# A change to a kernel

A Trainium2 kernel in raw Bass. Each change is traced through the code before it is run; then its result is given, and at the end why.

## The inputs

From the reference program:

~~~python
kernel_name = 'mk_xattn_ffn_d2_seqx_r8_06e880'
~~~

The reference program's inputs, by name, type and shape:

~~~text
x: float32 [4, 256, 256]
ctx_1024: float32 [4, 256, 128]
L0_xattn_in_proj_w: float32 [256, 128]
L0_xattn_conv_w: float32 [256, 4]
L0_xattn_conv_b: float32 [256]
L0_xattn_x_proj_w: float32 [40, 256]
L0_xattn_dt_proj_w: float32 [256, 8]
L0_xattn_dt_proj_b: float32 [256]
L0_xattn_A_log: float32 [256, 16]
L0_xattn_D: float32 [256]
L0_ffn_w1: float32 [1024, 256]
L0_ffn_g1: float32 [256]
L0_ffn_w2: float32 [256, 1024]
L0_ffn_g2: float32 [1024]
L1_xattn_Wq: float32 [128, 128]
L1_xattn_bq: float32 [128]
L1_xattn_Wk: float32 [128, 128]
L1_xattn_bk: float32 [128]
L1_ffn_w_gate: float32 [256, 64]
L1_ffn_w13: float32 [64, 256, 192]
L1_ffn_w2: float32 [64, 96, 256]
~~~

## The kernel

This version passes the check below. Parts that the changes do not touch are left out, as marked.

~~~python
from contextlib import ExitStack
import concourse.bass as bass
from concourse import mybir
ALU = mybir.AluOpType
ACT = mybir.ActivationFunctionType
F32 = mybir.dt.float32
BF16 = mybir.dt.bfloat16
F16 = mybir.dt.float16
I32 = mybir.dt.int32
U32 = mybir.dt.uint32
AX = mybir.AxisListType.X
P = 128
ROUND = 12582912.0
class Steps:
    def __init__(self, engine, sem):
        self.engine, self.sem, self.n = engine, sem, 0
    def add(self, ins):
        self.n += 1
        ins.then_inc(self.sem, 1)
        return self.n
    def wait(self, n=None):
        self.engine.wait_ge(self.sem, self.n if n is None else n)
    def link(self, ins):
        self.add(ins)
        self.wait()
def mamba_ffn_attention_moe(nc, a, out, xln_dram, y_dram):
    B, L, DM = a["x"].shape
    DC = a["ctx_1024"].shape[2]
    DI = a["L0_xattn_in_proj_w"].shape[0]
    NH = DI // P
    DS = a["L0_xattn_A_log"].shape[1]
    TAPS = a["L0_xattn_conv_w"].shape[1]
    DR = a["L0_xattn_dt_proj_w"].shape[1]
    FF = a["L0_ffn_w1"].shape[0]
    E, H, I2 = a["L1_ffn_w13"].shape
    I = I2 // 2
    K = 8
    T = B * L
    NT = T // P
    LT = L // P
    KH = H // P
    FK = FF // P
    MT = T * K // P + E
    STEPS = NH * DS
    UNROLL = 12
    with ExitStack() as ctx:
        def sb(name, shape, dt=F32):
            return ctx.enter_context(nc.sbuf_tensor(name, shape, dt))
        def sem(name):
            return ctx.enter_context(nc.semaphore(name))
        EC = 4
        LATE = 20
# ... lines 53 to 56 left out
        area = sb("area", [P, 6400])
        xt = sb("xt", [P, NT, DM])
        ctxT = sb("ctxT", [P, T])
# ... lines 60 to 67 left out
        wgate = sb("wgate", [P, KH, E])
        small = sb("small", [P, 620])
        ps = ctx.enter_context(nc.psum_tensor("ps", [P, 8, 512], F32))
        def bank(i, n=1):
            return ps[:, i:i + n, :].rearrange("p a c -> p (a c)")
        def part(t, at, n, dt=F32):
            v = t[:, at:at + n]
            return v if dt == F32 else v.bitcast(dt)
# ... lines 76 to 95 left out
        mv = small[:, 48:64].rearrange("p (t s) -> p t s", t=NT)
        rstd, nbias = small[:, 64:72], small[:, 72:80]
# ... lines 98 to 103 left out
        t8 = [small[:, 512 + 8 * i:520 + 8 * i] for i in range(13)]
# ... lines 105 to 108 left out
        wT = w2qT[:, 0:1024].bitcast(F32)
        qT = late[:, 6144:7168]
        kT = ctxT
        loaded = {n: sem("loaded_" + n) for n in ("ctx", "proj", "vectors", "x", "ffn", "g2", "w13", "w2e")}
        names = ("consts ctxT_ps ctxT wT_ps wT dtxT_ps dtxT xin_ps xin conv u_ready qk_ps qk bc_ps bc_hi bc dpre_ps xabs relu eneg lnp delta_ready "
                 "du_ready z_ready bmat b_copied cmat dA dbu scan hc ysum y_ready yT_ps x1 "
                 "energy att_max att_exp att_norm attT_ps attT wabs wtot wmean_ready wquant wqT_ps wqT "
                 "dve_chain act_chain pool_chain stats sq stored_out "
                 "ffn_var ffn_std ffn_scale xn q1 q1T_ps q1T h_ps h_relu h_sq h_ss hg r2_var r2_std q2 q2T_ps q2T o_ps x2 "
                 "at_var at_std at_norm at_ln at_lnT_ps at_lnT at_ps x3 ro_var ro_std ro_norm ro_ln ro_lnT_ps ro_lnT ro_consts "
                 "logits logit_shift logit_exp mask rank counts te te_ps te_row onehots onehots_read idx_ps idx xln_stored "
                 "m_T m_gT m_h m_silu m_act m_aT m_actT m_y_ps m_y out_tile").split()
        s = {n: sem(n) for n in names}
        gathered = [sem(f"gathered{r}") for r in range(UNROLL)]
        stored = [sem(f"stored{r}") for r in range(UNROLL // 3)]
        picked = [sem(f"picked{t}") for t in range(NT)]
        r_buf = [part(big, 1024 * i, 1024) for i in range(2)]
        h_buf = [part(big, 2048 + 1024 * i, 1024) for i in range(2)]
        hg_buf = [part(big, 4096 + 1024 * i, 1024) for i in range(2)]
# ... lines 128 to 133 left out
        w2T = w2qT.rearrange("p (k d) -> p k d", k=FK)
        ln = part(area, 0, 2048).rearrange("p (t d) -> p t d", t=NT)
        lnT = part(area, 2048, 2048).rearrange("p (t k c) -> p t k c", t=NT, k=KH)
        wdense = part(area, 5248, 512).rearrange("p (t e) -> p t e", t=NT)
        key = part(area, 5760, 512).rearrange("p (t e) -> p t e", t=NT)
        probs = g2[:, 0:512].rearrange("p (t e) -> p t e", t=NT)
        rest = g2[:, 512:1024].rearrange("p (t e) -> p t e", t=NT)
        mask = ctxT[:, 0:256].bitcast(BF16).rearrange("p (t e) -> p t e", t=NT)
        iota = ctxT[:, 256:320].bitcast(F16)
        RING = 4
        hot_r = [ctxT[:, 320 + 64 * i:384 + 64 * i].bitcast(F16) for i in range(RING)]
        hot_i = [ctxT[:, 576 + 64 * i:640 + 64 * i].bitcast(F16) for i in range(RING)]
        before = ctxT[:, 832:896].bitcast(BF16)
        onesb = ctxT[:, 896:960].bitcast(BF16)
        idx = g1[:, 0:128].bitcast(U32)
        slot = g1[:, 128:192].bitcast(U32)
        slot8 = g1[:, 192:256]
        ntile, tend, base = small[:, 176:240], small[:, 240:304], small[:, 304:368]
        te_row = wgate[0:1, :, :].rearrange("p k e -> p (k e)").bitcast(I32)
        icol, rcol = ctxT[:, 960:1024], stat.rearrange("p t s -> p (t s)")
        g_buf = [part(area, 256 * i, 256) for i in range(UNROLL)]
# ... lines 155 to 160 left out
        def first_free(i, ring):
            return not isinstance(i, int) or i >= ring
        def skewed(engine, parts):
            first = 5
            loops = (MT - 2 - first) // UNROLL
            def body(j):
                for lag, part_ in parts:
                    i = j + lag
                    if 0 <= i < MT:
                        part_(i, i % UNROLL, i // UNROLL)
            for j in range(-2, first):
                body(j)
            with engine.Fori(0, loops) as q:
                for c in range(UNROLL):
                    for lag, part_ in parts:
                        i0 = first + c + lag
                        part_(q * UNROLL + i0, i0 % UNROLL, q + i0 // UNROLL)
            for j in range(first + loops * UNROLL, MT + 1):
                body(j)
        block = ctx.enter_context(nc.Block())
        @block.sync
        def _(sp):
# ... lines 183 to 188 left out
            ):
                sp.dma_start(dst, src).then_inc(loaded["proj"], 16)
            sp.dma_start(xt[:], a["x"].rearrange("b (h p) d -> p (b h) d", p=P)).then_inc(loaded["x"], 16)
            for dst, src in (
                (w1_raw.rearrange("p (j c) -> p j c", j=FK), a["L0_ffn_w1"].rearrange("(j p) c -> p j c", p=P)),
# ... lines 194 to 198 left out
            def load_w13(e):
                sp.dma_start(w13e[:, e:e + EC, :, :].rearrange("p e k d -> p (e k) d"), a["L1_ffn_w13"][e:e + EC].rearrange("e (k p) d -> p (e k) d", p=P)
                             ).then_inc(loaded["w13"], 16)
# ... lines 202 to 206 left out
            for e in range(0, E, 16):
                sp.dma_start(w2e[:, e:e + 16, :], a["L1_ffn_w2"][e:e + 16].rearrange("e p d -> p e d")).then_inc(loaded["w2e"], 16)
            sp.wait_ge(s["x3"], NT)
            for e in range(E - LATE, E, EC):
                load_w13(e)
            sp.wait_ge(s["ro_ln"], NT)
            sp.dma_start(xln_dram.rearrange("(t p) d -> p t d", p=P), ln).then_inc(s["xln_stored"], 16)
            def store(i, n, turn):
                sp.wait_ge(s["m_y"], i + 1)
                sp.dma_start(y_dram[bass.ds(i * P, P), :], y_buf[n % 4]).then_inc(stored[n % 4], 16)
            skewed(sp, [(-1, store)])
            for t in range(NT):
                sp.wait_ge(s["out_tile"], t + 1)
                sp.dma_start(out.rearrange("b (h p) d -> p (b h) d", p=P)[:, t, :], xt[:, t, :]).then_inc(s["stored_out"], 16)
            sp.wait_ge(s["stored_out"], 16 * NT)
        @block.gpsimd
        def _(pool):
# ... lines 224 to 228 left out
            st.add(pool.memset(xin[:, :, :, 0:TAPS - 1], 0.0))
            st.wait()
            st.link(pool.affine_select(out=ident[:], in_=ident[:], compare_op=ALU.not_equal, fill=1.0, base=0, pattern=[[-1, P]], channel_multiplier=1))
            st.link(pool.affine_select(out=identb[:], in_=identb[:], compare_op=ALU.not_equal, fill=1.0, base=0, pattern=[[-1, P]], channel_multiplier=1))
# ... lines 233 to 267 left out
        def _(v):
            st = Steps(v, s["dve_chain"])
# ... lines 270 to 287 left out
            for c in range(2):
                for k in range(TAPS):
                    for h in range(NH):
# ... lines 291 to 297 left out
                        else:
                            st.wait(prev[h])
                            ins = v.scalar_tensor_tensor(out=cv, in0=src, scalar=w, in1=cv, op0=ALU.mult, op1=ALU.add)
                        if k == TAPS - 1:
# ... lines 302 to 306 left out
                if c == 0:
                    v.wait_ge(s["sq"], 1)
                    st.link(v.reciprocal(rstd, rstd))
                    v.scalar_tensor_tensor(out=nbias, in0=mv[:, :, 0], scalar=-1.0, in1=rstd, op0=ALU.mult, op1=ALU.mult).then_inc(s["stats"], 1)
                    v.wait_ge(s["wtot"], 1)
                    st.link(v.tensor_scalar(wmean, ps[:, 3, 0:2], 1.0 / (FF * DM), 1e-5, ALU.mult, ALU.max))
                    v.reciprocal(wscale, wmean).then_inc(s["wmean_ready"], 1)
            def halves(t, c):
                return t[:, :, 512 * c:512 * c + 512]
            bc, r1 = bank(0, 2)[0:96, :], lb[5][0:96, :]
            def split_bc():
                v.wait_ge(s["bc_hi"], 1)
                st.link(v.tensor_tensor(r1, bc, bcs, ALU.subtract))
                st.add(v.tensor_copy(bcs[32:64, :], r1[32:64, :]))
                st.link(v.tensor_copy(bcs[64:96, :], r1[64:96, :]))
                v.tensor_tensor(bcs[64:96, :], r1[64:96, :], bcs[64:96, :], ALU.subtract).then_inc(s["bc"], 1)
            for c in range(2):
                v.wait_ge(s["eneg"], c + 1)
# ... lines 325 to 338 left out
            for i in range(2):
                st.add(v.memset(lb[i].rearrange("p (b l) -> p b l", b=B)[:, :, 0:1], 0.0))
            st.wait()
            for n in range(STEPS):
                h, i = n // DS, n % 2
# ... lines 344 to 348 left out
                if n >= 2:
                    v.wait_ge(s["ysum"], n - 1)
                v.tensor_tensor(lb[6 + i], bank(2, 2), lb[4 + i], ALU.mult).then_inc(s["hc"], 1)
                if n < NT:
                    v.wait_ge(s["energy"], n + 1)
                    v.tensor_reduce(nmax[:, n:n + 1], ps[:, 6, 0:L], AX, ALU.max, negate=True).then_inc(s["att_max"], 1)
                if 1 <= n <= NT:
                    v.wait_ge(s["att_exp"], n)
                    st.link(v.reciprocal(arec[:, n - 1:n], asum[:, n - 1:n]))
                    v.tensor_scalar(ex[:, (n - 1) % 2, :], ex[:, (n - 1) % 2, :], arec[:, n - 1:n], None, ALU.mult).then_inc(s["att_norm"], 1)
                if n % DS == DS - 1:
                    v.wait_ge(s["ysum"], n + 1)
# ... lines 361 to 364 left out
            def take_stats(sem_, need, t):
                v.wait_ge(sem_, need)
                bn[t] = st.add(v.bn_stats(stat[:, t, :], xt[:, t, :]))
            def variance(c, a1, a2, var):
                for t in range(NT)[c]:
                    st.wait(bn[t])
                    last_ = st.add(v.bn_aggr(mv[:, t, :], stat[:, t, :]))
                st.wait(last_)
                v.tensor_scalar(rstd[:, c], mv[:, c, 1], a1, a2, ALU.mult, ALU.add).then_inc(s[var], 1)
            def norm(c, std, n, done_):
                v.wait_ge(s[std], n)
                st.link(v.reciprocal(rstd[:, c], rstd[:, c]))
                v.scalar_tensor_tensor(out=nbias[:, c], in0=mv[:, c, 0], scalar=-1.0, in1=rstd[:, c], op0=ALU.mult, op1=ALU.mult).then_inc(s[done_], 1)
            for q in range(NT // 2 + 1):
                if q < NT // 2:
                    v.wait_ge(s["yT_ps"], q + 1)
                    v.tensor_tensor(xt[:, 2 * q:2 * q + 2, :].rearrange("p t c -> p (t c)"), bank(q),
                                    xt[:, 2 * q:2 * q + 2, :].rearrange("p t c -> p (t c)"), ALU.add).then_inc(s["x1"], 1)
                if q >= 1:
                    for t in (2 * q - 2, 2 * q - 1):
                        take_stats(s["x1"], q, t)
            HALF = NT // 2
# ... lines 387 to 389 left out
            for g, c in enumerate(tiles):
                for t in range(NT)[c]:
                    st.add(v.scalar_tensor_tensor(out=xn[:, t, :], in0=xt[:, t, :], scalar=mv[:, t, 0:1], in1=g1[:], op0=ALU.subtract, op1=ALU.mult))
                st.wait()
                st.link(v.tensor_reduce(amax[:, c], xn[:, c, :], AX, ALU.max, apply_absolute_value=True))
                if g == 0:
# ... lines 396 to 400 left out
                st.link(v.tensor_scalar(qs[:, c], qs[:, c], 127.0, None, ALU.mult))
                v.tensor_tensor(f[:, c], qs[:, c], rstd[:, c], ALU.mult).then_inc(s["ffn_scale"], 1)
                st.add(v.tensor_scalar(oscale[:, c], amax[:, c], 1.0 / 127.0, wmean[:, 0:1], ALU.mult, ALU.mult))
            for g, c in enumerate(tiles):
                v.wait_ge(s["xn"], HALF * (g + 1))
                v.tensor_scalar(q1[:, c, :], xn[:, c, :], ROUND, -ROUND, ALU.add, ALU.add).then_inc(s["q1"], 1)
            for g in range(2):
                v.wait_ge(s["q1T_ps"], g + 1)
                if g == 1:
                    st.wait()
                v.tensor_scalar(q1T[:, :, 512 * g:512 * g + 512].rearrange("p k (t c) -> p t k c", t=4),
                                bank(6 + g).bitcast(BF16).rearrange("p (t k c) -> p t k c", t=4, k=KH), -128.0, 127.0, ALU.max, ALU.min).then_inc(s["q1T"], 1)
            def ffn_quant(t):
                c = slice(t, t + 1)
                v.wait_ge(s["r2_std"], t + 1)
                st.link(v.reciprocal(t8[5][:, c], t8[5][:, c]))
                st.link(v.tensor_scalar(t8[6][:, c], t8[6][:, c], t8[5][:, c], 1e-5, ALU.mult, ALU.max))
                st.link(v.reciprocal(t8[7][:, c], t8[6][:, c]))
                st.link(v.tensor_scalar(t8[7][:, c], t8[7][:, c], 127.0, t8[5][:, c], ALU.mult, ALU.mult))
                st.add(v.tensor_scalar(hg_buf[t % 2], hg_buf[t % 2], t8[7][:, c], ROUND, ALU.mult, ALU.add))
                st.link(v.tensor_scalar(t8[8][:, c], t8[6][:, c], 1.0 / 127.0, wmean[:, 1:2], ALU.mult, ALU.mult))
                if t >= 2:
                    v.wait_ge(s["q2T_ps"], t - 1)
                v.tensor_scalar(q2_buf[t % 2], hg_buf[t % 2], -ROUND, 127.0, ALU.add, ALU.min).then_inc(s["q2"], 1)
            def ffn_max(t):
                v.wait_ge(s["hg"], t + 1)
                st.add(v.tensor_reduce(t8[6][:, t:t + 1], hg_buf[t % 2], AX, ALU.max, apply_absolute_value=True))
            def ffn_var(t):
                v.wait_ge(s["h_ss"], t + 1)
                v.tensor_scalar(t8[5][:, t:t + 1], t8[5][:, t:t + 1], 1.0 / FF, 1e-6, ALU.mult, ALU.add).then_inc(s["r2_var"], 1)
            def ffn_add(t):
                v.wait_ge(s["o_ps"], t + 1)
                st.wait()
                v.scalar_tensor_tensor(out=xt[:, t, :], in0=ps[:, 6 + t % 2, 0:DM], scalar=t8[8][:, t:t + 1], in1=xt[:, t, :], op0=ALU.mult, op1=ALU.add).then_inc(s["x2"], 1)
            def ffn_stats(t):
                take_stats(s["x2"], t + 1, t)
                if t % HALF == HALF - 1:
                    variance(tiles[t // HALF], 1.0, 1e-5, "at_var")
            for j in range(NT + 5):
                for off, part_ in ((-1, ffn_quant), (0, ffn_max), (0, ffn_var), (-4, ffn_add), (-5, ffn_stats)):
                    if 0 <= j + off < NT:
                        part_(j + off)
                if j - 5 == HALF:
                    norm(tiles[0], "at_std", 1, "at_norm")
            norm(tiles[1], "at_std", 2, "at_norm")
            for t in range(NT + 1):
                if t < NT:
                    v.wait_ge(s["at_ps"], t + 1)
                    v.tensor_tensor(xt[:, t, :], ps[:, 4 + t % 4, 0:L], xt[:, t, :], ALU.add).then_inc(s["x3"], 1)
                if t >= 1:
                    take_stats(s["x3"], t, t - 1)
                if t == HALF:
                    variance(tiles[0], 1.0, 1e-5, "ro_var")
            norm(tiles[0], "ro_std", 1, "ro_norm")
            variance(tiles[1], 1.0, 1e-5, "ro_var")
            norm(tiles[1], "ro_std", 2, "ro_norm")
            v.wait_ge(s["logits"], 1)
            logits = bank(4).rearrange("p (t e) -> p t e", t=NT)
            st.link(v.tensor_reduce(t8[1], logits, AX, ALU.max))
            v.tensor_tensor(probs, logits, t8[1].unsqueeze(2).broadcast_to([P, NT, E]), ALU.subtract).then_inc(s["logit_shift"], 1)
            v.wait_ge(s["logit_exp"], 1)
            st.link(v.tensor_reduce(t8[2], probs, AX, ALU.add))
            st.link(v.reciprocal(t8[2], t8[2]))
            st.link(v.tensor_tensor(probs, probs, t8[2].unsqueeze(2).broadcast_to([P, NT, E]), ALU.mult))
            for t in range(NT):
                st.link(v.max(out=slot8[:, K * t:K * t + K], in_=probs[:, t, :]))
                st.link(v.match_replace(rest[:, t, :], slot8[:, K * t:K * t + K], probs[:, t, :], -1.0))
            v.tensor_scalar(mask, rest, 0.0, None, ALU.is_lt).then_inc(s["mask"], 1)
            st.link(v.tensor_reduce(t8[3], slot8.rearrange("p (t k) -> p t k", t=NT), AX, ALU.add))
            st.link(v.reciprocal(t8[3], t8[3]))
            v.wait_ge(s["mask"], 1)
            st.link(v.tensor_tensor(wdense, probs, mask, ALU.mult))
            st.link(v.tensor_tensor(wdense, wdense, t8[3].unsqueeze(2).broadcast_to([P, NT, E]), ALU.mult))
            v.wait_ge(s["counts"], 1)
            st.link(v.tensor_scalar(ntile, ps[:, 6, 0:E], 1.0 / P, 0.5 - 0.5 / P, ALU.mult, ALU.add))
            st.link(v.tensor_scalar(ntile, ntile, ROUND, -ROUND, ALU.add, ALU.add))
            st.link(v.tensor_tensor_scan(tend, ones[:, 0:E], ntile, 0.0, ALU.mult, ALU.add))
            st.link(v.tensor_scalar(rest[:, 0, :], tend, t8[0][:, 0:1], None, ALU.is_le))
            st.link(v.tensor_reduce(t8[4][:, 0:1], rest[:, 0, :], AX, ALU.add))
            v.tensor_scalar(t8[4][:, 0:1], t8[4][:, 0:1], float(E - 1), None, ALU.min).then_inc(s["te"], 1)
            st.link(v.tensor_tensor(base, tend, ntile, ALU.subtract))
            st.link(v.tensor_scalar(base, base, float(P), 1.0, ALU.mult, ALU.add))
            v.wait_ge(s["rank"], 1)
            st.link(v.tensor_tensor(key, bank(5).rearrange("p (t e) -> p t e", t=NT), base.unsqueeze(1).broadcast_to([P, NT, E]), ALU.add))
            st.link(v.tensor_tensor(key, key, mask, ALU.mult))
            for t in range(NT):
                st.add(v.max(out=slot8[:, K * t:K * t + K], in_=key[:, t, :]))
            st.wait()
            s0 = rest[:, 1, :]
            st.link(v.tensor_scalar(s0, slot8, -1.0, None, ALU.add))
            st.add(v.tensor_copy(slot, s0))
            st.link(v.tensor_scalar(icol, s0, 1.0 / P, -(0.5 - 0.5 / P), ALU.mult, ALU.add))
            st.link(v.tensor_scalar(icol, icol, ROUND, -ROUND, ALU.add, ALU.add))
            rc = rest[:, 2, :]
            st.link(v.scalar_tensor_tensor(out=rc, in0=icol, scalar=-float(P), in1=s0, op0=ALU.mult, op1=ALU.add))
            v.wait_ge(s["te_ps"], 1)
            v.tensor_copy(te_row, ps[0:1, 7, 0:P]).then_inc(s["te_row"], 1)
            v.wait_ge(s["ro_consts"], 1)
            for n in range(NT * K):
                if n >= RING:
                    v.wait_ge(s["onehots_read"], n - RING + 1)
                st.add(v.tensor_scalar(hot_r[n % RING], iota, rc[:, n:n + 1], None, ALU.is_equal))
                v.tensor_scalar(hot_i[n % RING], iota, icol[:, n:n + 1], t8[0][:, n // K:n // K + 1], ALU.is_equal, ALU.mult).then_inc(s["onehots"], 1)
            v.wait_ge(s["idx_ps"], 1)
            v.tensor_copy(idx, ps[:, 6, 0:P]).then_inc(s["idx"], 1)
            def gate_up(i, n, turn):
                v.wait_ge(s["m_silu"], i + 1)
                if first_free(i, 2):
                    v.wait_ge(s["m_aT"], i - 1)
                v.tensor_tensor(act_buf[n % 2], ps[:, 2 + n % 2, I:I2], silu_buf[n % 2], ALU.mult).then_inc(s["m_act"], 1)
            def turn_act(i, n, turn):
                v.wait_ge(s["m_aT"], i + 1)
                if first_free(i, 2):
                    v.wait_ge(s["m_y_ps"], i - 1)
                v.tensor_copy(actT_buf[n % 2][0:I, :], ps[0:I, 4 + n % 2, 0:P]).then_inc(s["m_actT"], 1)
            def take_y(i, n, turn):
                v.wait_ge(s["m_y_ps"], i + 1)
                if first_free(i, 4):
                    v.wait_ge(stored[n % 4], turn * 48 + 16 * (n // 4))
                v.tensor_copy(y_buf[n % 4], ps[:, 6 + n % 2, 0:H]).then_inc(s["m_y"], 1)
            skewed(v, [(1, gate_up), (0, turn_act), (-1, take_y)])
            for t in range(NT):
                for k in range(K):
                    n = t * K + k
                    st.add(v.scalar_tensor_tensor(out=rest[:, 3, :], in0=key[:, t, :], scalar=slot8[:, n:n + 1], in1=wdense[:, t, :],
                                                  op0=ALU.is_equal, op1=ALU.mult, accum_out=icol[:, n:n + 1]))
                    st.wait()
                v.wait_ge(picked[t], 16 * K)
                for k in range(K):
                    n = t * K + k
                    ins = v.scalar_tensor_tensor(out=xt[:, t, :], in0=picks[:, n, :], scalar=icol[:, n:n + 1], in1=xt[:, t, :], op0=ALU.mult, op1=ALU.add)
                    if k < K - 1:
# ... lines 533 to 536 left out
        def _(act):
# ... lines 538 to 547 left out
            for i in range(2):
                act.wait_ge(s["ctxT_ps"], i + 1)
                act.copy(ctxT[:, 512 * i:512 * i + 512], bank(i)).then_inc(s["ctxT"], 1)
            act.wait_ge(s["consts"], 1)
            for h in range(NH):
                act.wait_ge(s["xin_ps"], h + 1)
                act.copy(xin[:, h, :, TAPS - 1:TAPS - 1 + L], bank(4 + 2 * h, 2).rearrange("p (b l) -> p b l", b=B)).then_inc(s["xin"], 1)
            act.wait_ge(s["stats"], 1)
            act.activation(rstd, rstd, ACT.Sqrt).then_inc(s["sq"], 1)
            act.wait_ge(loaded["ffn"], 16 * 4)
            for i, raw in enumerate((w1_raw, w2_raw)):
# ... lines 559 to 561 left out
            def conv_silu(c):
                for h in range(NH):
                    act.wait_ge(s["conv"], NH * c + h + 1)
                    act.activation(u[:, h, 512 * c:512 * c + 512], conv[h][:, 512 * c:512 * c + 512], ACT.Silu).then_inc(s["u_ready"], 1)
            conv_silu(0)
            act.wait_ge(s["stats"], 2)
            for t in range(NT):
                b, h = t // LT, t % LT
                act.activation(z[:, h, b * L:(b + 1) * L], xt[:, t, :], ACT.Silu, bias=nbias[:, t:t + 1], scale=rstd[:, t:t + 1]).then_inc(s["z_ready"], 1)
            conv_silu(1)
            act.wait_ge(s["qk_ps"], 1)
            act.activation(qT, bank(0, 2), ACT.Identity, bias=bq).then_inc(s["qk"], 1)
            act.wait_ge(s["qk_ps"], 2)
            act.activation(kT[:, :], bank(2, 2), ACT.Identity, bias=bk).then_inc(s["qk"], 1)
            for c in range(2):
                for h in range(NH):
                    act.wait_ge(s["dpre_ps"], NH * c + h + 1)
                    act.activation(lb[c][:, 512 * h:512 * h + 512], bank(4 + 2 * h + c), ACT.Abs, bias=dtb[:, h:h + 1]).then_inc(s["xabs"], 1)
                act.wait_ge(s["xabs"], NH * c + NH)
                act.activation(lb[c], lb[c], ACT.Exp, scale=-1.0).then_inc(s["eneg"], 1)
                for h in range(NH):
                    act.activation(du[:, h, 512 * c:512 * c + 512], bank(4 + 2 * h + c), ACT.Relu, bias=dtb[:, h:h + 1]).then_inc(s["relu"], 1)
            act.wait_ge(s["bc_ps"], 1)
            act.copy(bcs, bank(0, 2)[0:96, :]).then_inc(s["bc_hi"], 1)
            st.link(act.activation(Aneg, Aneg, ACT.Exp))
            st.link(act.mul(Aneg, Aneg, -1.0))
            for c in range(2):
                act.wait_ge(s["eneg"], c + 1)
                act.activation(delta[:, :, 512 * c:512 * c + 512], lb[c].rearrange("p (h t) -> p h t", h=NH), ACT.Ln, bias=1.0).then_inc(s["lnp"], 1)
            for g in range(4):
                act.wait_ge(s["wqT_ps"], g + 1)
# ... lines 593 to 596 left out
            def decay(n):
                h = n // DS
                if n >= 2:
                    act.wait_ge(s["scan"], n - 1)
                act.activation(lb[n % 2].rearrange("p (b l) -> p b l", b=B)[:, :, 1:L],
                               delta[:, h, :].rearrange("p (b l) -> p b l", b=B)[:, :, 1:L],
                               ACT.Exp, scale=Aneg[:, h, n % DS:n % DS + 1]).then_inc(s["dA"], 1)
            def copy_b(n):
                act.wait_ge(s["bmat"], n + 1)
                if n >= 2:
                    act.wait_ge(s["dbu"], n - 1)
                act.copy(bsb[n % 2], bank(0, 2)).then_inc(s["b_copied"], 1)
            copy_b(0)
            copy_b(1)
            decay(0)
            for n in range(STEPS):
# ... lines 613 to 616 left out
                if n < NT:
                    act.wait_ge(s["att_max"], n + 1)
                    if n >= 2:
                        act.wait_ge(s["attT_ps"], n - 1)
                    act.activation(ex[:, n % 2, :], ps[:, 6, 0:L], ACT.Exp, bias=nmax[:, n:n + 1], accum_out=asum[:, n:n + 1]).then_inc(s["att_exp"], 1)
                if 2 <= n < NT + 2:
                    t = n - 2
                    act.wait_ge(s["attT_ps"], t + 1)
                    act.copy(attT[:, :, t // LT, (t % LT) * P:(t % LT + 1) * P], ps[:, 7, 0:2 * P].rearrange("p (k c) -> p k c", k=LT)).then_inc(s["attT"], 1)
            act.wait_ge(s["ffn_var"], 1)
            act.activation(rstd, rstd, ACT.Sqrt).then_inc(s["ffn_std"], 1)
            for t in range(NT):
                act.wait_ge(s["ffn_scale"], t // (NT // 2) + 1)
                act.activation(xn[:, t, :], xn[:, t, :], ACT.Identity, scale=t8[1][:, t:t + 1]).then_inc(s["xn"], 1)
            for j in range(NT + 2):
                if j < NT:
                    act.wait_ge(s["h_ps"], j + 1)
                    if j >= 2:
                        act.wait_ge(s["h_ss"], j - 1)
                    act.activation(r_buf[j % 2], bank(2 * (j % 2), 2), ACT.Relu, scale=t8[4][:, j:j + 1]).then_inc(s["h_relu"], 1)
                    act.wait_ge(s["h_relu"], j + 1)
                    if j >= 2:
                        act.wait_ge(s["hg"], j - 1)
                    act.activation(h_buf[j % 2], r_buf[j % 2], ACT.Square).then_inc(s["h_sq"], 1)
                if 1 <= j <= NT:
                    act.wait_ge(s["r2_var"], j)
                    act.activation(t8[5][:, j - 1:j], t8[5][:, j - 1:j], ACT.Sqrt).then_inc(s["r2_std"], 1)
                if j < NT:
                    act.wait_ge(s["h_sq"], j + 1)
                    act.activation(r_buf[j % 2], h_buf[j % 2], ACT.Square, accum_out=t8[5][:, j:j + 1]).then_inc(s["h_ss"], 1)
                if j >= 2:
                    t = j - 2
                    act.wait_ge(s["q2T_ps"], t + 1)
                    if t >= 2:
                        act.wait_ge(s["o_ps"], t - 1)
                    act.copy(q2T_buf[t % 2].rearrange("p k c -> p (k c)"), bank(4 + t % 2).bitcast(BF16)).then_inc(s["q2T"], 1)
            for name in ("at", "ro"):
                def root(g):
                    act.wait_ge(s[name + "_var"], g + 1)
                    half = rstd[:, g * (NT // 2):(g + 1) * (NT // 2)]
                    act.activation(half, half, ACT.Sqrt).then_inc(s[name + "_std"], 1)
                def normed(g):
                    act.wait_ge(s[name + "_norm"], g + 1)
                    for t in range(g * (NT // 2), (g + 1) * (NT // 2)):
                        if name == "ro":
                            act.wait_ge(s["at_lnT_ps"], NT // 2)
                        act.activation(ln[:, t, :], xt[:, t, :], ACT.Identity, bias=nbias[:, t:t + 1], scale=rstd[:, t:t + 1]).then_inc(s[name + "_ln"], 1)
                def turned(g):
                    act.wait_ge(s[name + "_lnT_ps"], g + 1)
                    act.copy(lnT[:, 2 * g:2 * g + 2, :, :].rearrange("p t k c -> p (t k c)"), bank(g)).then_inc(s[name + "_lnT"], 1)
                root(0)
                normed(0)
                turned(0)
                root(1)
                turned(1)
                normed(1)
                turned(2)
                turned(3)
            act.wait_ge(s["logit_shift"], 1)
            act.activation(probs, probs, ACT.Exp).then_inc(s["logit_exp"], 1)
            def take_gT(i, n, turn):
                act.wait_ge(s["m_T"], i + 1)
                if first_free(i, 2):
                    act.wait_ge(s["m_h"], i - 1)
                act.copy(gT_buf[n % 2], ps[:, n % 2, 0:H]).then_inc(s["m_gT"], 1)
            def silu(i, n, turn):
                act.wait_ge(s["m_h"], i + 1)
                if first_free(i, 2):
                    act.wait_ge(s["m_act"], i - 1)
                act.activation(silu_buf[n % 2], ps[:, 2 + n % 2, 0:I], ACT.Silu).then_inc(s["m_silu"], 1)
            skewed(act, [(2, take_gT), (1, silu)])
        @block.tensor
        def _(pe):
# ... lines 690 to 703 left out
            ins.then_inc(s["wT_ps"], 1)
            pe.wait_ge(s["ctxT"], 2)
            pe.wait_ge(s["wT"], 1)
            for h in range(NH):
# ... lines 708 to 749 left out
            pe.wait_ge(s["bc"], 1)
            def spread(at, row, done):
                for c in range(2):
                    ins = pe.matmul(bank(at + c), sel[:, row:row + 1].broadcast_to([96, P]), bcs[:, c * 512:(c + 1) * 512], start=True, stop=True)
                ins.then_inc(done, 1)
            def spread_b(n):
                if n >= 1:
                    pe.wait_ge(s["b_copied"], n)
                spread(0, n % DS, s["bmat"])
            def energies(t):
                pe.matmul(ps[:, 6, 0:L], qT[:, t * P:(t + 1) * P], kT[:, (t // LT) * L:(t // LT + 1) * L], start=True, stop=True
                          ).then_inc(s["energy"], 1)
            spread_b(0)
            pe.wait_ge(s["wqT"], 4)
            spread(2, DS, s["cmat"])
            spread_b(1)
            pe.wait_ge(s["du_ready"], NH)
            energies(0)
            for n in range(STEPS):
                h, i = n // DS, n % 2
                if n + 2 < STEPS:
                    spread_b(n + 2)
                pe.wait_ge(s["hc"], n + 1)
                if n + 1 < STEPS:
                    spread(2, DS + (n + 1) % DS, s["cmat"])
                if n == DS:
                    pe.wait_ge(s["y_ready"], 1)
                for c in range(2):
                    ins = pe.matmul(bank(4 + c), ident[:], lb[6 + i][:, c * 512:(c + 1) * 512], start=n % DS == 0, stop=n % DS == DS - 1)
                ins.then_inc(s["ysum"], 1)
                if n + 1 < NT:
                    pe.wait_ge(s["att_exp"], n + 1)
                    energies(n + 1)
                if 1 <= n <= NT:
                    t = n - 1
# ... lines 785 to 802 left out
            def ffn_up(t):
                pe.wait_ge(s["q1T"], t // 4 + 1)
                pe.wait_ge(s["x1"], NT // 2)
                if t >= 2:
                    pe.wait_ge(s["h_relu"], t - 1)
                for c in range(2):
                    for k in range(KH):
                        ins = pe.matmul(bank(2 * (t % 2) + c), q1T[:, k, t * P:(t + 1) * P], w1T[:, k, c * 512:(c + 1) * 512], start=k == 0, stop=k == KH - 1)
                ins.then_inc(s["h_ps"], 1)
            def ffn_turn(t):
                pe.wait_ge(s["q2"], t + 1)
                if t >= 2:
                    pe.wait_ge(s["q2T"], t - 1)
                for k in range(FK):
                    ins = pe.transpose(bank(4 + t % 2).bitcast(BF16)[:, k * P:(k + 1) * P], q2_buf[t % 2][:, k * P:(k + 1) * P], identb[:])
                ins.then_inc(s["q2T_ps"], 1)
            def ffn_down(t):
                pe.wait_ge(s["q2T"], t + 1)
                pe.wait_ge(s["q1T"], 2)
                if t >= 2:
                    pe.wait_ge(s["x2"], t - 1)
                for k in range(FK):
                    ins = pe.matmul(ps[:, 6 + t % 2, 0:DM], q2T_buf[t % 2][:, k, :], w2T[:, k, :], start=k == 0, stop=k == FK - 1)
                ins.then_inc(s["o_ps"], 1)
# ... lines 827 to 830 left out
            def turn_ln(name):
                for t in range(NT):
                    pe.wait_ge(s[name + "_ln"], t + 1)
                    for k in range(KH):
                        ins = pe.transpose(ps[:, t // 2, ((t % 2) * KH + k) * P:((t % 2) * KH + k + 1) * P], ln[:, t, k * P:(k + 1) * P], ident[:])
                    if t % 2 == 1:
                        ins.then_inc(s[name + "_lnT_ps"], 1)
            turn_ln("at")
            for t in range(NT):
                if t == 0:
                    pe.wait_ge(s["q2T"], NT)
                if t == 2:
                    pe.wait_ge(s["x2"], NT)
                pe.wait_ge(s["at_lnT"], t // 2 + 1)
                if t >= 4:
                    pe.wait_ge(s["x3"], t - 3)
                for k in range(LT):
                    ins = pe.matmul(ps[:, 4 + t % 4, 0:L], lnT[:, t, k, :], attT[:, k, t // LT, :], start=k == 0, stop=k == LT - 1)
                ins.then_inc(s["at_ps"], 1)
            turn_ln("ro")
            pe.wait_ge(s["x3"], NT)
            for t in range(NT):
                pe.wait_ge(s["ro_lnT"], t // 2 + 1)
                for k in range(KH):
                    ins = pe.matmul(ps[:, 4, t * E:(t + 1) * E], lnT[:, t, k, :], wgate[:, k, :], start=k == 0, stop=k == KH - 1)
            ins.then_inc(s["logits"], 1)
            pe.wait_ge(s["mask"], 1)
            pe.wait_ge(s["ro_consts"], 1)
            for t in range(NT):
                ins = pe.matmul(ps[:, 6, 0:E], onesb, mask[:, t, :], start=t == 0, stop=t == NT - 1)
            ins.then_inc(s["counts"], 1)
            for t in range(NT):
                for j in range(t):
                    pe.matmul(ps[:, 5, t * E:(t + 1) * E], onesb, mask[:, j, :], start=j == 0, stop=False)
                ins = pe.matmul(ps[:, 5, t * E:(t + 1) * E], before, mask[:, t, :], start=t == 0, stop=True)
            ins.then_inc(s["rank"], 1)
            pe.wait_ge(s["te"], 1)
            pe.transpose(ps[0:1, 7, 0:P], t8[4][:, 0:1], ident[:]).then_inc(s["te_ps"], 1)
            for n in range(NT * K):
                pe.wait_ge(s["onehots"], n + 1)
                pe.matmul(ps[:, 6, 0:P], hot_r[n % RING], hot_i[n % RING], start=n == 0, stop=n == NT * K - 1).then_inc(s["onehots_read"], 1)
            pe.wait_ge(s["onehots_read"], NT * K)
            pe.sem_inc(s["idx_ps"], 1)
            expert_regs = [pe.alloc_register(f"expert{r}") for r in range(4)]
            def load_expert(i, n):
                pe.load(expert_regs[n % 4], te_row[0:1, bass.ds(i, 1)])
            def expert(n):
                return pe.snap(expert_regs[n % 4], min_val=0, max_val=E - 1)
            def turn_g(i, n, turn):
                pe.wait_ge(gathered[n], turn * 16 + 16)
                if first_free(i, 2):
                    pe.wait_ge(s["m_gT"], i - 1)
                for k in range(KH):
                    ins = pe.transpose(ps[:, n % 2, k * P:(k + 1) * P], g_buf[n][:, k * P:(k + 1) * P], ident[:])
                ins.then_inc(s["m_T"], 1)
# ... lines 886 to 899 left out
            def turn_act(i, n, turn):
                pe.wait_ge(s["m_act"], i + 1)
                if first_free(i, 2):
                    pe.wait_ge(s["m_actT"], i - 1)
                pe.transpose(ps[0:I, 4 + n % 2, 0:P], act_buf[n % 2], ident[:]).then_inc(s["m_aT"], 1)
            def down(i, n, turn):
                at = down_at.pop(n) if n in down_at else expert(n) * H
                pe.wait_ge(s["m_actT"], i + 1)
                if first_free(i, 2):
                    pe.wait_ge(s["m_y"], i - 1)
                pe.matmul(ps[:, 6 + n % 2, 0:H], actT_buf[n % 2][0:I, :], big[0:I, bass.ds(at, H)], start=True, stop=True).then_inc(s["m_y_ps"], 1)
            pe.wait_ge(s["te_row"], 1)
            pe.wait_ge(s["idx"], 1)
# ... lines 913 to 916 left out
_INS = ['x', 'ctx_1024', 'L0_xattn_in_proj_w', 'L0_xattn_conv_w', 'L0_xattn_conv_b', 'L0_xattn_x_proj_w', 'L0_xattn_dt_proj_w',
        'L0_xattn_dt_proj_b', 'L0_xattn_A_log', 'L0_xattn_D', 'L0_ffn_w1', 'L0_ffn_g1', 'L0_ffn_w2', 'L0_ffn_g2',
        'L1_xattn_Wq', 'L1_xattn_bq', 'L1_xattn_Wk', 'L1_xattn_bk', 'L1_ffn_w_gate', 'L1_ffn_w13', 'L1_ffn_w2']
def kernel(**inputs):
# ... lines 921 to 926 left out
    for name in _INS:
        v = _np.ascontiguousarray(inputs[name])
        arrays[f"in_{name}_dram"] = v
        args[name] = nc.dram_tensor(f"in_{name}_dram", v.shape, _mybir.dt.from_np(v.dtype), kind="ExternalInput").ap()
    out = nc.dram_tensor("out_0_dram", args["x"].shape, F32, kind="ExternalOutput").ap()
    xln_dram = nc.dram_tensor("xln_dram", (1024, 256), F32, kind="Internal").ap()
    y_dram = nc.dram_tensor("y_dram", (128 * 128, 256), F32, kind="Internal").ap()
# ... lines 934 to 937 left out
~~~

## The check

Each version is built for the chip and then run in the instruction-level simulator with its race detector on. The run must end, and the outputs must be finite and agree with the reference within bounds. A version can fail by a data race, a semaphore race, a deadlock, NaN or inf, wrong values, a read of memory that it has not written, or a refusal by the build. The simulator fills memory that was never written with NaN and refuses most reads of bytes that still belong to an earlier tile.

## Change 1, to the kernel above

~~~diff
--- before.py
+++ after.py
@@ -115,7 +115,7 @@
                  "energy att_max att_exp att_norm attT_ps attT wabs wtot wmean_ready wquant wqT_ps wqT "
                  "dve_chain act_chain pool_chain stats sq stored_out "
                  "ffn_var ffn_std ffn_scale xn q1 q1T_ps q1T h_ps h_relu h_sq h_ss hg r2_var r2_std q2 q2T_ps q2T o_ps x2 "
-                 "at_var at_std at_norm at_ln at_lnT_ps at_lnT at_ps x3 ro_var ro_std ro_norm ro_ln ro_lnT_ps ro_lnT ro_consts "
+                 "at_var at_std at_ln at_lnT_ps at_lnT at_ps x3 ro_var ro_std ro_ln ro_lnT_ps ro_lnT ro_consts "
                  "logits logit_shift logit_exp mask rank counts te te_ps te_row onehots onehots_read idx_ps idx xln_stored "
                  "m_T m_gT m_h m_silu m_act m_aT m_actT m_y_ps m_y out_tile").split()
         s = {n: sem(n) for n in names}
@@ -140,9 +140,9 @@
         rest = g2[:, 512:1024].rearrange("p (t e) -> p t e", t=NT)
         mask = ctxT[:, 0:256].bitcast(BF16).rearrange("p (t e) -> p t e", t=NT)
         iota = ctxT[:, 256:320].bitcast(F16)
-        RING = 4
-        hot_r = [ctxT[:, 320 + 64 * i:384 + 64 * i].bitcast(F16) for i in range(RING)]
-        hot_i = [ctxT[:, 576 + 64 * i:640 + 64 * i].bitcast(F16) for i in range(RING)]
+        hot_r = [part(area, 2048 + 512 * i, 512, F16).rearrange("p (k c) -> p k c", k=K) for i in range(2)]
+        hot_i = [part(area, 3072 + 512 * i, 512, F16).rearrange("p (k c) -> p k c", k=K) for i in range(2)]
+        row16, tile16 = ctxT[:, 320:352].bitcast(F16), ctxT[:, 352:384].bitcast(F16)
         before = ctxT[:, 832:896].bitcast(BF16)
         onesb = ctxT[:, 896:960].bitcast(BF16)
         idx = g1[:, 0:128].bitcast(U32)
@@ -374,7 +374,8 @@
             def norm(c, std, n, done_):
                 v.wait_ge(s[std], n)
                 st.link(v.reciprocal(rstd[:, c], rstd[:, c]))
-                v.scalar_tensor_tensor(out=nbias[:, c], in0=mv[:, c, 0], scalar=-1.0, in1=rstd[:, c], op0=ALU.mult, op1=ALU.mult).then_inc(s[done_], 1)
+                for t in range(NT)[c]:
+                    v.tensor_scalar(ln[:, t, :], xt[:, t, :], mv[:, t, 0:1], rstd[:, t:t + 1], ALU.subtract, ALU.mult).then_inc(s[done_], 1)
             for q in range(NT // 2 + 1):
                 if q < NT // 2:
                     v.wait_ge(s["yT_ps"], q + 1)
@@ -441,8 +442,8 @@
                     if 0 <= j + off < NT:
                         part_(j + off)
                 if j - 5 == HALF:
-                    norm(tiles[0], "at_std", 1, "at_norm")
-            norm(tiles[1], "at_std", 2, "at_norm")
+                    norm(tiles[0], "at_std", 1, "at_ln")
+            norm(tiles[1], "at_std", 2, "at_ln")
             for t in range(NT + 1):
                 if t < NT:
                     v.wait_ge(s["at_ps"], t + 1)
@@ -451,26 +452,30 @@
                     take_stats(s["x3"], t, t - 1)
                 if t == HALF:
                     variance(tiles[0], 1.0, 1e-5, "ro_var")
-            norm(tiles[0], "ro_std", 1, "ro_norm")
+            v.wait_ge(s["at_lnT_ps"], NT // 2)
+            norm(tiles[0], "ro_std", 1, "ro_ln")
             variance(tiles[1], 1.0, 1e-5, "ro_var")
-            norm(tiles[1], "ro_std", 2, "ro_norm")
-            v.wait_ge(s["logits"], 1)
-            logits = bank(4).rearrange("p (t e) -> p t e", t=NT)
-            st.link(v.tensor_reduce(t8[1], logits, AX, ALU.max))
-            v.tensor_tensor(probs, logits, t8[1].unsqueeze(2).broadcast_to([P, NT, E]), ALU.subtract).then_inc(s["logit_shift"], 1)
-            v.wait_ge(s["logit_exp"], 1)
-            st.link(v.tensor_reduce(t8[2], probs, AX, ALU.add))
-            st.link(v.reciprocal(t8[2], t8[2]))
-            st.link(v.tensor_tensor(probs, probs, t8[2].unsqueeze(2).broadcast_to([P, NT, E]), ALU.mult))
-            for t in range(NT):
-                st.link(v.max(out=slot8[:, K * t:K * t + K], in_=probs[:, t, :]))
-                st.link(v.match_replace(rest[:, t, :], slot8[:, K * t:K * t + K], probs[:, t, :], -1.0))
-            v.tensor_scalar(mask, rest, 0.0, None, ALU.is_lt).then_inc(s["mask"], 1)
+            norm(tiles[1], "ro_std", 2, "ro_ln")
+            logits = [ps[:, 4 + 3 * g, 0:HALF * E].rearrange("p (t e) -> p t e", t=HALF) for g in range(2)]
+            def wide(col):
+                return col.unsqueeze(2).broadcast_to([P, HALF, E])
+            for g, c in enumerate(tiles):
+                v.wait_ge(s["logits"], g + 1)
+                st.link(v.tensor_reduce(t8[1][:, c], logits[g], AX, ALU.max))
+                v.tensor_tensor(probs[:, c, :], logits[g], wide(t8[1][:, c]), ALU.subtract).then_inc(s["logit_shift"], 1)
+            for g, c in enumerate(tiles):
+                v.wait_ge(s["logit_exp"], g + 1)
+                st.link(v.tensor_reduce(t8[2][:, c], probs[:, c, :], AX, ALU.add))
+                st.link(v.reciprocal(t8[2][:, c], t8[2][:, c]))
+                st.link(v.tensor_tensor(probs[:, c, :], probs[:, c, :], wide(t8[2][:, c]), ALU.mult))
+                top = [st.add(v.max(out=slot8[:, K * t:K * t + K], in_=probs[:, t, :])) for t in range(NT)[c]]
+                for t, done in zip(range(NT)[c], top):
+                    st.wait(done)
+                    st.add(v.match_replace(rest[:, t, :], slot8[:, K * t:K * t + K], probs[:, t, :], -1.0))
+                st.wait()
+                v.tensor_scalar(mask[:, c, :], rest[:, c, :], 0.0, None, ALU.is_lt).then_inc(s["mask"], 1)
             st.link(v.tensor_reduce(t8[3], slot8.rearrange("p (t k) -> p t k", t=NT), AX, ALU.add))
             st.link(v.reciprocal(t8[3], t8[3]))
-            v.wait_ge(s["mask"], 1)
-            st.link(v.tensor_tensor(wdense, probs, mask, ALU.mult))
-            st.link(v.tensor_tensor(wdense, wdense, t8[3].unsqueeze(2).broadcast_to([P, NT, E]), ALU.mult))
             v.wait_ge(s["counts"], 1)
             st.link(v.tensor_scalar(ntile, ps[:, 6, 0:E], 1.0 / P, 0.5 - 0.5 / P, ALU.mult, ALU.add))
             st.link(v.tensor_scalar(ntile, ntile, ROUND, -ROUND, ALU.add, ALU.add))
@@ -491,16 +496,21 @@
             st.add(v.tensor_copy(slot, s0))
             st.link(v.tensor_scalar(icol, s0, 1.0 / P, -(0.5 - 0.5 / P), ALU.mult, ALU.add))
             st.link(v.tensor_scalar(icol, icol, ROUND, -ROUND, ALU.add, ALU.add))
-            rc = rest[:, 2, :]
-            st.link(v.scalar_tensor_tensor(out=rc, in0=icol, scalar=-float(P), in1=s0, op0=ALU.mult, op1=ALU.add))
+            st.add(v.tensor_copy(tile16, icol))
+            st.link(v.scalar_tensor_tensor(out=row16, in0=icol, scalar=-float(P), in1=s0, op0=ALU.mult, op1=ALU.add))
             v.wait_ge(s["te_ps"], 1)
             v.tensor_copy(te_row, ps[0:1, 7, 0:P]).then_inc(s["te_row"], 1)
             v.wait_ge(s["ro_consts"], 1)
-            for n in range(NT * K):
-                if n >= RING:
-                    v.wait_ge(s["onehots_read"], n - RING + 1)
-                st.add(v.tensor_scalar(hot_r[n % RING], iota, rc[:, n:n + 1], None, ALU.is_equal))
-                v.tensor_scalar(hot_i[n % RING], iota, icol[:, n:n + 1], t8[0][:, n // K:n // K + 1], ALU.is_equal, ALU.mult).then_inc(s["onehots"], 1)
+            for t in range(NT):
+                if t >= 2:
+                    v.wait_ge(s["onehots_read"], t - 1)
+                eight = slice(K * t, K * t + K)
+                spread_iota = iota.unsqueeze(1).broadcast_to([P, K, P])
+                st.add(v.tensor_tensor(hot_i[t % 2], spread_iota, tile16[:, eight].unsqueeze(2).broadcast_to([P, K, P]), ALU.is_equal))
+                eq = st.n
+                st.add(v.tensor_tensor(hot_r[t % 2], spread_iota, row16[:, eight].unsqueeze(2).broadcast_to([P, K, P]), ALU.is_equal))
+                st.wait()
+                v.tensor_scalar(hot_i[t % 2], hot_i[t % 2], t8[0][:, t:t + 1], None, ALU.mult).then_inc(s["onehots"], 1)
             v.wait_ge(s["idx_ps"], 1)
             v.tensor_copy(idx, ps[:, 6, 0:P]).then_inc(s["idx"], 1)
             def gate_up(i, n, turn):
@@ -520,6 +530,9 @@
                 v.tensor_copy(y_buf[n % 4], ps[:, 6 + n % 2, 0:H]).then_inc(s["m_y"], 1)
             skewed(v, [(1, gate_up), (0, turn_act), (-1, take_y)])
             for t in range(NT):
+                if t == 0:
+                    st.link(v.tensor_tensor(wdense, probs, mask, ALU.mult))
+                    st.link(v.tensor_tensor(wdense, wdense, t8[3].unsqueeze(2).broadcast_to([P, NT, E]), ALU.mult))
                 for k in range(K):
                     n = t * K + k
                     st.add(v.scalar_tensor_tensor(out=rest[:, 3, :], in0=key[:, t, :], scalar=slot8[:, n:n + 1], in1=wdense[:, t, :],
@@ -655,25 +668,19 @@
                     act.wait_ge(s[name + "_var"], g + 1)
                     half = rstd[:, g * (NT // 2):(g + 1) * (NT // 2)]
                     act.activation(half, half, ACT.Sqrt).then_inc(s[name + "_std"], 1)
-                def normed(g):
-                    act.wait_ge(s[name + "_norm"], g + 1)
-                    for t in range(g * (NT // 2), (g + 1) * (NT // 2)):
-                        if name == "ro":
-                            act.wait_ge(s["at_lnT_ps"], NT // 2)
-                        act.activation(ln[:, t, :], xt[:, t, :], ACT.Identity, bias=nbias[:, t:t + 1], scale=rstd[:, t:t + 1]).then_inc(s[name + "_ln"], 1)
                 def turned(g):
                     act.wait_ge(s[name + "_lnT_ps"], g + 1)
                     act.copy(lnT[:, 2 * g:2 * g + 2, :, :].rearrange("p t k c -> p (t k c)"), bank(g)).then_inc(s[name + "_lnT"], 1)
                 root(0)
-                normed(0)
                 turned(0)
+                turned(1)
                 root(1)
-                turned(1)
-                normed(1)
                 turned(2)
                 turned(3)
-            act.wait_ge(s["logit_shift"], 1)
-            act.activation(probs, probs, ACT.Exp).then_inc(s["logit_exp"], 1)
+            for g in range(2):
+                act.wait_ge(s["logit_shift"], g + 1)
+                half = probs[:, g * (NT // 2):(g + 1) * (NT // 2), :]
+                act.activation(half, half, ACT.Exp).then_inc(s["logit_exp"], 1)
             def take_gT(i, n, turn):
                 act.wait_ge(s["m_T"], i + 1)
                 if first_free(i, 2):
@@ -767,11 +774,13 @@
             energies(0)
             for n in range(STEPS):
                 h, i = n // DS, n % 2
-                if n + 2 < STEPS:
-                    spread_b(n + 2)
+                if n == 0:
+                    spread_b(2)
                 pe.wait_ge(s["hc"], n + 1)
                 if n + 1 < STEPS:
                     spread(2, DS + (n + 1) % DS, s["cmat"])
+                if n + 3 < STEPS:
+                    spread_b(n + 3)
                 if n == DS:
                     pe.wait_ge(s["y_ready"], 1)
                 for c in range(2):
@@ -852,9 +861,11 @@
             for t in range(NT):
                 pe.wait_ge(s["ro_lnT"], t // 2 + 1)
                 for k in range(KH):
-                    ins = pe.matmul(ps[:, 4, t * E:(t + 1) * E], lnT[:, t, k, :], wgate[:, k, :], start=k == 0, stop=k == KH - 1)
-            ins.then_inc(s["logits"], 1)
-            pe.wait_ge(s["mask"], 1)
+                    at = (t % (NT // 2)) * E
+                    ins = pe.matmul(ps[:, 4 + 3 * (t // (NT // 2)), at:at + E], lnT[:, t, k, :], wgate[:, k, :], start=k == 0, stop=k == KH - 1)
+                if t % (NT // 2) == NT // 2 - 1:
+                    ins.then_inc(s["logits"], 1)
+            pe.wait_ge(s["mask"], 2)
             pe.wait_ge(s["ro_consts"], 1)
             for t in range(NT):
                 ins = pe.matmul(ps[:, 6, 0:E], onesb, mask[:, t, :], start=t == 0, stop=t == NT - 1)
@@ -866,10 +877,12 @@
             ins.then_inc(s["rank"], 1)
             pe.wait_ge(s["te"], 1)
             pe.transpose(ps[0:1, 7, 0:P], t8[4][:, 0:1], ident[:]).then_inc(s["te_ps"], 1)
-            for n in range(NT * K):
-                pe.wait_ge(s["onehots"], n + 1)
-                pe.matmul(ps[:, 6, 0:P], hot_r[n % RING], hot_i[n % RING], start=n == 0, stop=n == NT * K - 1).then_inc(s["onehots_read"], 1)
-            pe.wait_ge(s["onehots_read"], NT * K)
+            for t in range(NT):
+                pe.wait_ge(s["onehots"], t + 1)
+                for k in range(K):
+                    ins = pe.matmul(ps[:, 6, 0:P], hot_r[t % 2][:, k, :], hot_i[t % 2][:, k, :], start=t == k == 0, stop=t == NT - 1 and k == K - 1)
+                ins.then_inc(s["onehots_read"], 1)
+            pe.wait_ge(s["onehots_read"], NT)
             pe.sem_inc(s["idx_ps"], 1)
             expert_regs = [pe.alloc_register(f"expert{r}") for r in range(4)]
             def load_expert(i, n):
~~~

### Trace

1. The hunks in order.
   - Names: `at_norm` and `ro_norm` go.
   - `hot_r` and `hot_i` move from ctxT to area words 2048-4095, two buffers each. `row16` and `tile16` take ctxT 320-383.
   - `norm`: DVE writes `ln` itself and increments `at_ln` or `ro_ln` per tile.
   - Router: logits are halved over banks 4 and 7. `logits`, `logit_shift`, `logit_exp` and `mask` now count to 2. `wdense` moves behind the MoE loop.
   - One-hots: made eight at a time. `onehots` and `onehots_read` count to 8.
   - ACT: `normed` goes, `turned(1)` moves before `root(1)`, and Exp is done in halves.
   - PE: `spread_b` moves, and the logits and one-hot matmuls are rearranged.

2. Sizes. T=1024, NT=8, K=8, and MT=128 matches y_dram, so E=64.
   - A hot buffer is 512 words = 1024 fp16 = 8*128. The four end at 2560, 3072, 3584 and 4096.
   - `row16` is 32 words = 64 fp16 = NT*K, and so is `tile16`. Mask ends at 256, iota at 320, these at 384, and `before` starts at 832. Nothing overlaps.

3. Do the hot buffers hit live `lnT` (area 2048-4095)? The last readers are the logits matmuls. DVE waits `logits` >= 2, whose increment sits on the t=7 matmul, and matmuls complete in program order. `g_buf` (area 0-3071) overlaps too. The gather waits are left out, but a gather needs `idx`, written after `idx_ps`, which PE raises after `onehots_read` >= 8. The true data chain orders them.

4. `norm` on DVE, "at", half 0, at j=9. It waits `at_std` >= 1, links the reciprocal, then reads `xt`, `mv` and `rstd`. `xt` tiles 0-3 were covered by `take_stats` waiting `x2`. `mv` was covered by `st.wait(last_)` in `variance`. Can `at_std` arrive? `root(0)` follows ACT's FFN loop, whose last trip needs `q2T_ps` 8 (DVE `ffn_quant(7)` at j=8) and `o_ps` 6. `at_var` 1 comes from `ffn_stats(3)` at j=8. No cycle.

5. Does the new writer of `ln` lose an order the old one had? The old ACT writes followed ACT's FFN work and `at_norm`. DVE now sits at the place that raised `at_norm`, and has waited on `at_std`, raised by an ACT instruction after that work. For half 1, `at_std` 2 follows `turned(1)`, hence `at_lnT_ps` 2, hence PE's FFN work. PE's transposes overwrite banks 0-3, which ACT read as `h_ps`. `at_ln` from DVE still carries ACT's completion through `at_std`.

6. ACT order in "at": root(0), turned(0), turned(1), root(1).
   - `turned(1)` needs `at_lnT_ps` 2, that is `at_ln` 4, all given by the first `norm`. PE then waits `at_ln` 5 from the second `norm`, which needs `root(1)` and `at_var` 2 from DVE's j=12 trip. That trip needs `o_ps` 8, and PE must issue its FFN downs before `turn_ln`; that loop is partly left out, but this PE order is unchanged.
   - Counts reach 8 `at_ln`, 4 `at_lnT_ps` and 2 `at_std`.

7. "ro". DVE waits `at_lnT_ps` >= 4 before overwriting `ln`, which replaces the wait inside removed `normed`. `x3` up to 8 is waited in `take_stats` before half 1; half 0 has `x3` too. The DMA of `ln` waits `ro_ln` >= 8. `nbias` is no longer needed here, since the subtraction uses `mv`. The printed code holds no other use of the removed names; the unseen pool lines are not guessed at.

8. Logits. Bank 4 gets t=0..3 at columns 0-255, bank 7 gets t=4..7. Bank 7 last held at_ps for t=3 and 7, read before `x3` 8, on which PE waits. Each start clears bits of closed groups only, data stays. Does PE meet DVE in a bank? DVE reads bank 4 after `logits` 1 while PE writes bank 7, and bank 7 is read after `logits` 2. Counts go to 6, rank to 5. The transpose to bank 7 waits `te`, issued by DVE after both reads.

9. Softmax halves. `logit_shift` g+1 → Exp on half g → `logit_exp` g+1, on disjoint columns. The maxima are collected with `st.add`, and each `match_replace` waits its own number. A full `st.wait()` precedes `mask`. `t8[3]` reads `slot8` after those waits.

10. The removed `v.wait_ge(s["mask"], 1)`: does DVE read its own mask unordered? The Vector engine page of the Trainium skill warns that its drain does not make a same-engine read-after-write safe. The next reader is `tensor_tensor(key, key, mask)`, behind `v.wait_ge(s["counts"], 1)`. PE increments `counts` only after `mask` >= 2, so the order is carried across.

11. `wdense` late. It reads `probs` (g2 0-511), `mask` and `t8[3]`, all complete through chain waits. Do MoE buffers overwrite them? The layout of `act_buf`, `y_buf`, `gT_buf` and `picks` is left out. In the printed names, `rest[:, 3, :]` in g2 and `icol` in ctxT serve the same final stage, and g2 has no other printed user there. This stays open, without a printed line showing a clash. Both writes are linked before the picks loop.

12. One-hots. `tile16` and `row16` are both finished by the following `link`.
   - t=0: writes hot_i[0] and hot_r[0], `st.wait()`, multiply in place, `onehots` 1.
   - t=2: waits `onehots_read` 1, which is tile 0 read.
   - t=7: waits 6, which is tile 5 read.
   - PE: 8 matmuls per t, start only at t=k=0, stop at the 64th. `start=t == k == 0` chains correctly.
   - Values: rows and tiles up to 127, token numbers up to 1023, all exact in fp16.
   - Shapes: iota [P,1→8,128] against [P,8→,1→128]. Operands are SBUF, and all tiles span the partitions from 0, so both inputs share a start quadrant. `eq` is unused and harmless.

13. `spread_b`. n=0: spread_b(2) waits `b_copied` 2 (copies before ACT's loop). Then `hc` 1, cmat, and spread_b(3) waits `b_copied` 3.
   - ACT lines 613-616 are left out. `copy_b(2)` must precede ACT's printed n=0 attention block, since those lines stand before it, and it needs `bmat` 3 and `dbu` 1, both already due by `hc` 1.
   - Middle n=5: spread_b(8) needs copy_b(7), needing `bmat` 8 (spread at n=4) and `dbu` 6, done before hc(5). ACT's preceding trip needs att_max 5, whose energies(4) was issued at PE trip 3.
   - Last: n=STEPS-4 issues spread_b(STEPS-1). All indices are issued once. Bank 0-1 is overwritten only after its ACT copy.
   - The `ysum` matmul of n now follows that wait, but copy_b(n+2) needs nothing from `ysum` n. No cycle.

14. Weighing. No fault was found on printed lines. The riskiest new access is the late read of `probs` and `mask` after the MoE loop, whose safety rests on unseen buffer positions. DVE's own read of `mask` is closed by `v.wait_ge(s["counts"], 1)`, and the `ln` overwrite by `v.wait_ge(s["at_lnT_ps"], NT // 2)`. The forecast is a pass.

Verdict before the run: it passes the check (chance of passing: 82 in 100).

### Result

The version passed the check.

## Why change 1 passed

A near version failed with a data race:

~~~text
PsumBankConflict: PSUM bank conflict (core 0): DVE READ(ps) and the earlier PE WRITE(ps) both use PSUM bank 4, partitions 0-31, and nothing orders them: the earlier instruction is PE instruction #543 and engine DVE is only synchronized with PE instructions through #535.
Prior Instruction I-3979 :  PE Matmult out=[dt.float32@ps_set+2496:[[4096, 128], [1, 64]]] in=[dt.float32@wgate_set+64:[[128, 128], [1, 64]], dt.float32@area_set+3968:[[6400, 128], [1, 128]]] start_tensor_calc=False stop_tensor_calc=True tile_size=(128, 128) tile_position=(0, 0)  update:S[logits]++1
[cut]
~~~

From that version to this one (the hunks that bear on the fault; 3 others are left out):

~~~diff
--- before.py
+++ after.py
@@ -457,11 +457,11 @@
             variance(tiles[1], 1.0, 1e-5, "ro_var")
             norm(tiles[1], "ro_std", 2, "ro_ln")
-            logits = bank(4).rearrange("p (t e) -> p t e", t=NT)
+            logits = [ps[:, 4 + 3 * g, 0:HALF * E].rearrange("p (t e) -> p t e", t=HALF) for g in range(2)]
             def wide(col):
                 return col.unsqueeze(2).broadcast_to([P, HALF, E])
             for g, c in enumerate(tiles):
                 v.wait_ge(s["logits"], g + 1)
-                st.link(v.tensor_reduce(t8[1][:, c], logits[:, c, :], AX, ALU.max))
-                v.tensor_tensor(probs[:, c, :], logits[:, c, :], wide(t8[1][:, c]), ALU.subtract).then_inc(s["logit_shift"], 1)
+                st.link(v.tensor_reduce(t8[1][:, c], logits[g], AX, ALU.max))
+                v.tensor_tensor(probs[:, c, :], logits[g], wide(t8[1][:, c]), ALU.subtract).then_inc(s["logit_shift"], 1)
             for g, c in enumerate(tiles):
                 v.wait_ge(s["logit_exp"], g + 1)
@@ -857,5 +862,6 @@
                 pe.wait_ge(s["ro_lnT"], t // 2 + 1)
                 for k in range(KH):
-                    ins = pe.matmul(ps[:, 4, t * E:(t + 1) * E], lnT[:, t, k, :], wgate[:, k, :], start=k == 0, stop=k == KH - 1)
+                    at = (t % (NT // 2)) * E
+                    ins = pe.matmul(ps[:, 4 + 3 * (t // (NT // 2)), at:at + E], lnT[:, t, k, :], wgate[:, k, :], start=k == 0, stop=k == KH - 1)
                 if t % (NT // 2) == NT // 2 - 1:
                     ins.then_inc(s["logits"], 1)
~~~

The easiest place to break was the halved router. DVE now starts on the first logits after `v.wait_ge(s["logits"], g + 1)` with g=0, while PE may still be computing tiles 4-7. What keeps this right is `ps[:, 4 + 3 * (t // (NT // 2)), at:at + E]`. Tiles 0-3 go to bank 4 and tiles 4-7 to bank 7, and DVE reads `logits[g]` from the matching bank.

The near version kept all eight tiles in bank 4. Its message names a PE matmul writing at `ps_set+2496`. That is 4*512+448, so bank 4, column 7*64, tile 7; `area_set+3968` and `wgate_set+64` give k=1. DVE was synchronized only through #535. The gap to #543 is eight matmuls, four tiles by two k, so only `logits` 1 had been waited for. The DVE reader is cut from the message; it is likely the first half's `tensor_reduce`. Its columns 0-255 do not overlap tile 7's 448-511, yet the bank is shared.

The rule comes from the message and from the Trainium skill's page on PSUM: two engines on one bank and quadrant must be ordered, whatever the columns. In the kernel before the change, a single `logits` increment after the last matmul protected bank 4. In the passing version, bank 7 is read only after `logits` 2.

The trace in hindsight. The forecast was right. Step 8 decided it: it asked whether PE meets DVE in a bank and closed it with the bank 4 and bank 7 split, the very lines in which the near version differs. Step 14 did not rank that place as the riskiest.

`mask` increments `s["mask"]`, not the DVE chain; its order also comes back through `counts`, as step 10 says.

Step 13 placed `copy_b(2)` by left-out ACT lines. Step 11 left the MoE buffer positions open, step 6 leaned on left-out PE lines, and step 3 on unseen gather waits. The pass settles these for the simulator's run only; a chip run is not run.

To carry over. When one completion count is split so that a reader starts on the first part early, check that the part still being written lies in another PSUM bank, or at least another quadrant; disjoint columns of one bank are not enough.
